# A change to a kernel

A Trainium2 kernel in raw Bass. Each change is traced through the code before it is run; then its result is given, and at the end why.

## The inputs

From the reference program:

~~~python
kernel_name = 'mk_lm_tower_d4_tok_ids256_r4_b9722d'
~~~

The reference program's inputs, by name, type and shape:

~~~text
x: int32 [4, 512]
mask_BSS_b0_1: bool [4, 512, 512]
fside_BSS_rel_dist: float32 [4, 512, 512]
L0_tok_atom_embed: float32 [100, 64]
L0_tok_neighbor_embed: float32 [100, 64]
L0_tok_w_rd: float32 [64]
L0_tok_w1: float32 [128, 64]
L0_tok_b1: float32 [64]
L0_tok_gamma: float32 [64]
L0_tok_beta: float32 [64]
L0_tok_w2: float32 [64, 64]
L0_tok_b2: float32 [64]
L0_attn_Wks: float32 [8, 64, 32]
L0_attn_Wqs: float32 [8, 64, 32]
L0_attn_Wvs: float32 [8, 64, 64]
L0_attn_Wo: float32 [8, 64, 64]
L0_ffn_gate_w: float32 [64, 16]
L0_ffn_gate_b: float32 [16]
L0_ffn_w1: float32 [16, 64, 128]
L0_ffn_b1: float32 [16, 128]
L0_ffn_w2: float32 [16, 128, 64]
L0_ffn_b2: float32 [16, 64]
L0_ffn_gamma: float32 [64]
L0_ffn_beta: float32 [64]
L1_attn_Wq: float32 [64, 64]
L1_attn_Wk: float32 [64, 64]
L1_attn_Wv: float32 [64, 64]
L1_ffn_W_gat: float32 [64, 16]
L1_ffn_att_src: float32 [4, 4]
L1_ffn_att_dst: float32 [4, 4]
L1_ffn_b_gat: float32 [16]
L1_ffn_ln_gamma: float32 [16]
L1_ffn_ln_beta: float32 [16]
L1_ffn_W1: float32 [4, 64, 128]
L1_ffn_b1: float32 [4, 128]
L1_ffn_W2: float32 [4, 128, 64]
L1_ffn_b2: float32 [4, 64]
L1_ffn_edge_index: int32 [2, 262144]
L2_attn_W_qkv: float32 [192, 64]
L2_attn_b_qkv: float32 [192]
L2_attn_kln_w: float32 [16, 1, 4]
L2_attn_kln_b: float32 [16, 1, 4]
L2_attn_vln_w: float32 [16, 1, 4]
L2_attn_vln_b: float32 [16, 1, 4]
L2_attn_W_proj: float32 [64, 64]
L2_attn_b_proj: float32 [64]
L2_ffn_router_w: float32 [8, 64]
L2_ffn_w1: float32 [8, 64, 64]
L2_ffn_b1: float32 [8, 64]
L2_ffn_w2: float32 [8, 64, 64]
L2_ffn_b2: float32 [8, 64]
L3_attn_Q: float32 [8, 32, 64]
L3_attn_K: float32 [8, 32, 64]
L3_attn_VO: float32 [8, 64, 64]
L3_ffn_ln1_w: float32 [64]
L3_ffn_ln2_w: float32 [64]
L3_ffn_wq: float32 [64, 64]
L3_ffn_wk: float32 [32, 64]
L3_ffn_wv: float32 [32, 64]
L3_ffn_wo: float32 [64, 64]
L3_ffn_router_w: float32 [8, 64]
L3_ffn_w1: float32 [8, 170, 64]
L3_ffn_w2: float32 [8, 64, 170]
L3_ffn_w3: float32 [8, 170, 64]
~~~

## The kernel

This version passes the check below. Parts that the changes do not touch are left out, as marked.

~~~python
from contextlib import ExitStack, contextmanager
import numpy as np
import concourse.bass as bass
from concourse import mybir
F32 = mybir.dt.float32
BF16 = mybir.dt.bfloat16
I32 = mybir.dt.int32
F8 = mybir.dt.float8e4
U8 = mybir.dt.uint8
U32 = mybir.dt.uint32
ALU = mybir.AluOpType
ACT = mybir.ActivationFunctionType
AX = mybir.AxisListType
P = 128
B, S, D = 4, 512, 64
NT = B * S // P
TB = S // P
N = B * S
# ... lines 19 to 23 left out
class Signal:
    def __init__(self, ctx, nc, name):
        self.sem = ctx.enter_context(nc.semaphore(name))
        self.count = 0
class Tally:
    def __init__(self, signal, start, per=0, i=0):
        self.s, self.start, self.per, self.i, self.k = signal, start, per, i, 0
# ... lines 31 to 35 left out
def bc(ap, axis, n):
    shape = list(ap.shape)
    shape.insert(axis, n)
    return ap.unsqueeze(axis).to_broadcast(shape)
# ... lines 40 to 42 left out
    at = {}
    a = 0
    for n, w in CONSTS.items():
        at[n] = out[:, a:a + w]
# ... lines 47 to 76 left out
def _program(nc, T, out, ctx):
    def sb(name, shape, dt=F32):
        return ctx.enter_context(nc.sbuf_tensor(name, shape, dt))
# ... lines 80 to 85 left out
    PS = ctx.enter_context(nc.psum_tensor("PS", [P, 8, 512], F32))
    PSh = PS[:].rearrange("p b n -> p (b n)").bitcast(BF16).rearrange("p (b n) -> p b n", b=8)
    @contextmanager
    def stage(pe=0, act=0, dve=0, pool=0, trips=1):
        per = lambda n: n if trips > 1 else 0
# ... lines 91 to 100 left out
        for s, n in marks:
            assert any(t.k for t, _ in made if t.s is s) == bool(n), s.sem
            for t, _ in made:
                assert t.s is not s or t.k in (0, n), (s.sem.name, t.k, n)
# ... lines 105 to 108 left out
    XT = XT2[0:D, :]
# ... lines 110 to 113 left out
    C, a = {}, 0
    for n, w in CONSTS.items():
        C[n] = Cc[:, a:a + w]
        a += w
    W = {}
# ... lines 119 to 134 left out
    ident = C["ident"]
    def flat(t):
        return t[:].rearrange("p a b -> p (a b)")
    def transposed(src, dst, width=D):
        with stage(pe=NT, act=4) as (block, tallies):
            @block.tensor
            def _(eng):
                pe, _, _, _ = tallies()
                for t in range(NT):
                    cols = slice((t % 4) * P, (t % 4 + 1) * P)
                    if width == 2 * D:
                        nc.tensor.matmul(PS[0:D, t // 4, cols], src[:, t, :], ident, start=True, stop=True)
                        nc.tensor.matmul(PS[D:2 * D, t // 4, cols], src[:, t, :], ident, start=True, stop=True, skip_group_check=True).then_inc(pe.up(), 1)
                    else:
                        nc.tensor.transpose(PS[0:width, t // 4, cols], src[:, t, :], ident).then_inc(pe.up(), 1)
            @block.scalar
            def _(eng):
                pe, act, _, _ = tallies()
                for c in range(4):
                    eng.wait_ge(tensor_done.sem, pe.at(4 * c + 4))
                    nc.scalar.copy(dst[:, c * 512:(c + 1) * 512], PS[0:width, c, :]).then_inc(act.up(), 1)
    def normalised(src, dst, eps=LN_EPS, center=True, gamma=None, beta=None, turned=None, act_fn=None, eps_out=None):
        n = 5 + 3 * center + (gamma is not None) + (beta is not None)
        with stage(act=1 + (act_fn is not None), dve=n - 0) as (block, tallies):
# ... lines 159 to 182 left out
            def _(eng):
                _, act, dve, _ = tallies()
                eng.wait_ge(vector_done.sem, dve.at(3 + 3 * center))
                nc.scalar.activation(st[:, 3, :], st[:, 2, :], ACT.Sqrt).then_inc(act.up(), 1)
                if act_fn is not None:
                    eng.wait_ge(vector_done.sem, dve.at(n))
                    nc.scalar.activation(dst[:], dst[:], act_fn).then_inc(act.up(), 1)
        if turned is not None:
            transposed(dst, turned, turned.shape[0])
    def projected(srcs, width, dst, bias=None, add=None):
        per_bank = 8
        nb = NT // per_bank
        with stage(pe=NT, dve=nb) as (block, tallies):
# ... lines 196 to 204 left out
            def _(eng):
                pe, _, dve, _ = tallies()
                for c in range(nb):
# ... lines 208 to 210 left out
                    if add is not None:
                        nc.vector.tensor_tensor(dst[:, tiles, :], p, add[:, tiles, :], ALU.add).then_inc(dve.up(), 1)
                    elif bias is not None:
                        nc.vector.tensor_tensor(dst[:, tiles, :], p, bc(bias, 1, per_bank), ALU.add).then_inc(dve.up(), 1)
                    else:
                        nc.vector.tensor_copy(dst[:, tiles, :], p).then_inc(dve.up(), 1)
    def summed(dst, x, y):
        with stage(dve=1) as (block, tallies):
            @block.vector
            def _(eng):
                _, _, dve, _ = tallies()
                nc.vector.tensor_tensor(dst[:], x[:], y[:], ALU.add).then_inc(dve.up(), 1)
    arena = sb("arena", [P, 15360])
    def part(at, shape, dt=F32, rows=P):
# ... lines 225 to 232 left out
    identh = sb("identh", [P, P], BF16)
    causalh = sb("causalh", [P, 2, P], BF16)
    QT = part(0, [3, S])
    KT = part(1536, [3, S])
# ... lines 237 to 266 left out
    def softmax_attention(nh, G, batch, project, vo_src, vo_of, values, dst, scale, ones=1.0, causal=False, rope=None):
# ... lines 268 to 292 left out
        bank = lambda u: 2 * (number[u] % 3)
        base = {x: x.count for x in (vo_turned, vo_ready, proj_done, roped, qk_ready, rows_done, max_done, split_done, max_turned, max_ready, cols_done,
                                     exp_done, mixed, ctx_ready, heads_out, norm_step, heads_normed, heads_added)}
        at = lambda signal, k: base[signal] + k + 1
# ... lines 297 to 311 left out
        with nc.Block() as block:
            @block.tensor
            def _(eng):
# ... lines 315 to 320 left out
                def proj(g):
# ... lines 322 to 420 left out
            def _(eng):
# ... lines 422 to 428 left out
                def maxima(g):
                    eng.wait_ge(max_turned.sem, at(max_turned, g))
                    nc.scalar.copy(MT[:, g % 2, :], PSh[:, bank(("T", g, 0)), 0:S]).then_inc(max_ready.sem, 1)
# ... lines 432 to 438 left out
                for s, (g, c) in enumerate(steps):
                    for p in range(NPAIR):
                        a = bank(("B", s, p))
                        eng.wait_ge(cols_done.sem, at(cols_done, s * NPAIR + p))
                        nc.scalar.activation(PT[:, s % 2, p, :, queries(c)], PS[:, a:a + 2, queries(c)], ACT.Exp, scale=scale).then_inc(exp_done.sem, 1)
# ... lines 444 to 451 left out
            def _(eng):
# ... lines 453 to 459 left out
                v.tensor_scalar(VO[:, :, D:D + 1].rearrange("p a b -> p (a b)"), C["last"].to_broadcast([P, 4]), ones, None, ALU.mult).then_inc(vo_ready.sem, 1)
# ... lines 461 to 463 left out
                def turned_pairs(g):
                    for k in range(PU):
                        a = bank(("P", g, k))
                        to = (QT, KT)[k]
# ... lines 468 to 470 left out
                        v.tensor_tensor(to[:, g % 3, :], PS[:, a, :], rope[0], ALU.mult).then_inc(roped.sem, 1)
# ... lines 472 to 524 left out
            def _(eng):
                def turned_pairs(g):
                    for k in range(PU):
                        to = (QT, KT)[k]
                        eng.wait_ge(roped.sem, at(roped, 2 * (PU * g + k) + 1))
                        nc.gpsimd.tensor_tensor(to[:, g % 3, :], to[:, g % 3, :], RS[:, k, :], ALU.add).then_inc(qk_ready.sem, 1)
# ... lines 531 to 559 left out
    turned = Signal(ctx, nc, "keys_turned")
# ... lines 561 to 566 left out
    def linear_attention(G, batch, project, vo_src, vo_of, values, dst, eps):
# ... lines 568 to 583 left out
        bank = lambda u: 2 * (number[u] % 3)
        base = {x: x.count for x in (vo_turned, vo_ready, proj_done, elu_part, qk_ready, diag_done, masked, turned, keys_ready, state_done, state_ready,
                                     mixed, ctx_ready, heads_out, norm_step, heads_normed, heads_added)}
        at = lambda signal, k: base[signal] + k + 1
# ... lines 588 to 600 left out
        with nc.Block() as block:
# ... lines 602 to 606 left out
            def _(eng):
# ... lines 608 to 613 left out
                def proj(g):
# ... lines 615 to 631 left out
                def turn(g):
# ... lines 633 to 635 left out
                    ins.then_inc(turned.sem, 1)
# ... lines 637 to 688 left out
            def _(eng):
                def elu(g):
# ... lines 691 to 696 left out
                    for k in range(2):
                        eng.wait_ge(elu_part.sem, at(elu_part, 4 * g + k))
                        nc.scalar.activation(EE[:, k, :], EE[:, k, :], ACT.Exp, scale=-1.0).then_inc(elu_part.sem, 1)
                for g in range(min(2, G)):
                    elu(g)
                for g in range(G):
                    a = bank(("T", g, 0))
                    eng.wait_ge(turned.sem, at(turned, g))
# ... lines 705 to 713 left out
            def _(eng):
# ... lines 715 to 719 left out
                v.tensor_copy(VO[:, :, D:D + 1].rearrange("p a b -> p (a b)"), C["last"].to_broadcast([P, 4])).then_inc(vo_ready.sem, 1)
                eng.wait_ge(vo_turned.sem, at(vo_turned, 0))
                v.tensor_copy(VO[:, 0:NV // 2, 0:D], PS[:, 7, 0:NV // 2 * D].rearrange("p (n d) -> p n d", d=D)).then_inc(vo_ready.sem, 1)
                def elu(g):
                    a = bank(("P", g, 0))
                    for k, to in ((0, QT), (1, KT)):
                        eng.wait_ge(elu_part.sem, at(elu_part, 4 * g + 2 + k))
                        v.scalar_tensor_tensor(out=to[:, g % 3, :], in0=PS[:, a + k, :], scalar=1.0, in1=EE[:, k, :], op0=ALU.add, op1=ALU.max).then_inc(qk_ready.sem, 1)
                def outs(g):
                    for p in range(2):
# ... lines 730 to 735 left out
                        v.tensor_scalar(oden[:], o[:, :, :, D], eps, None, ALU.add).then_inc(norm_step.sem, 1)
# ... lines 737 to 746 left out
                for g in range(G):
                    for p in range(2):
                        a = bank(("D", g, p))
                        eng.wait_ge(diag_done.sem, at(diag_done, 2 * g + p))
                        v.tensor_tensor(AT[:, p].rearrange("p j c n -> p (j c) n"), PS[:, a:a + 2, :].rearrange("p j (c n) -> p (j c) n", n=P), bc(C["lower"], 1, 2 * TB), ALU.mult).then_inc(masked.sem, 1)
# ... lines 752 to 772 left out
    def weight_products(pairs, dst, split):
        with stage(pe=1, act=1) as (block, tallies):
# ... lines 775 to 781 left out
            def _(eng):
                pe, act, _, _ = tallies()
                eng.wait_ge(tensor_done.sem, pe.at(1))
                nc.scalar.copy(dst[:, 0:len(pairs) * D], PS[0:D, 0, 0:len(pairs) * D]).then_inc(act.up(), 1)
# ... lines 786 to 796 left out
    GT2 = sb("GT2", [P, N], BF16)
# ... lines 798 to 810 left out
    def experts(E, T, rows, w1, w2, act_fn, gate, base, dst, b1=None, w3=None, b2=None, store=False):
        tiles = [(b, i) for b in range(B) for i in range(T)]
# ... lines 813 to 823 left out
        with nc.Block() as block:
            if store:
                @block.sync
                def _(eng):
                    for b in range(B):
                        eng.wait_ge(out_added.sem, a0 + b + 1)
                        eng.dma_start(out[b].rearrange("(t p) d -> p t d", p=P), dst[:, b * TB:(b + 1) * TB, :]).then_inc(written.sem, 16)
                    eng.wait_ge(written.sem, 16 * B)
            @block.tensor
            def _(eng):
# ... lines 834 to 844 left out
                def gates(n):
# ... lines 846 to 852 left out
                def down(n):
# ... lines 854 to 862 left out
                    nc.tensor.matmul(PS[half(i), out_bank(b), :], w2(i), HG[0:rows, n % 4, :],
                                     start=first, stop=i >= T - 2, skip_group_check=True).then_inc(down_done.sem, 1)
# ... lines 865 to 881 left out
            def _(eng):
                for n in range(U + LAG):
                    if n < U:
# ... lines 885 to 891 left out
                        bias = b1(i) if b1 else 0.0
                        nc.scalar.activation(HA[0:rows, n % 3, :], PS[0:rows, up_bank(n), :], act_fn, bias=bias).then_inc(hidden_done.sem, 1)
# ... lines 894 to 900 left out
            def _(eng):
                for n in range(U + LAG + 2):
# ... lines 903 to 917 left out
                    if LAG + 1 <= n < U + LAG + 1 and tiles[n - LAG - 1][1] == T - 1:
# ... lines 919 to 921 left out
                        nc.vector.tensor_tensor(dst[:, y, :], PS[:, out_bank(b), 0:TB * D].rearrange("p (t d) -> p t d", d=D), base[:, y, :], ALU.add).then_inc(out_added.sem, 1)
# ... lines 923 to 926 left out
    def features(w, srcs_T, dst, scale=None, bias=None):
        rows = dst.shape[0]
        with stage(pe=4, act=4) as (block, tallies):
            @block.tensor
            def _(eng):
                pe, _, _, _ = tallies()
                for c in range(4):
                    terms = w(c) if callable(w) else [(w, srcs_T[:, c * S:(c + 1) * S])]
                    for j, (l, r) in enumerate(terms):
                        ins = nc.tensor.matmul(PS[0:rows, c, :], l, r, start=(j == 0), stop=(j == len(terms) - 1))
                    ins.then_inc(pe.up(), 1)
            @block.scalar
            def _(eng):
                pe, act, _, _ = tallies()
                for c in range(4):
                    eng.wait_ge(tensor_done.sem, pe.at(c + 1))
                    nc.scalar.activation(dst[:, c * S:(c + 1) * S], PS[0:rows, c, :], ACT.Identity,
                                         bias=0.0 if bias is None else bias, scale=1.0 if scale is None else scale).then_inc(act.up(), 1)
# ... lines 945 to 950 left out
    ET = sb("ET", [D, N])
    Y = sb("Y", [P, NT, D])
    R = sb("R", [P, NT, D])
# ... lines 954 to 957 left out
    row = lambda n: W["r_" + n][:]
# ... lines 959 to 975 left out
    one = sb("one", [P, 1], I32)
# ... lines 977 to 1022 left out
    def opening():
        with nc.Block() as block:
# ... lines 1025 to 1036 left out
            def _(eng):
                v = nc.gpsimd
                eng.wait_ge(first_in.sem, 16 * (2 + len(FIRST)))
                v.tensor_copy(identh[:], ident).then_inc(made.sem, 1)
                v.tensor_scalar(notident[:], ident, -1.0, 1.0, ALU.mult, ALU.add).then_inc(made.sem, 1)
                v.tensor_copy(pickh[:], C["pick"]).then_inc(made.sem, 1)
                v.tensor_copy(causalh[:, 0, :], C["causal"]).then_inc(made.sem, 1)
                v.tensor_scalar(causalh[:, 1, :], C["lower"], -1.0, -NEG, ALU.add, ALU.mult).then_inc(made.sem, 1)
# ... lines 1045 to 1060 left out
            def _(eng):
# ... lines 1062 to 1098 left out
                v.tensor_scalar(OH[:], ids[:], C["col"][0:ATOMS], None, ALU.is_equal).then_inc(ids_hot.sem, 1)
# ... lines 1100 to 1157 left out
                v.tensor_tensor(own_bins, PS[:, 7, 0:LOWS * 4].rearrange("p (w c e) -> p w c e", c=4, e=4), C["quad"].unsqueeze(1).unsqueeze(3).to_broadcast([P, 16, 4, 4]), ALU.mult).then_inc(folded.sem, 1)
# ... lines 1159 to 1163 left out
            def _(eng):
# ... lines 1165 to 1178 left out
                def joint(t):
# ... lines 1180 to 1184 left out
                    nc.tensor.matmul(o, ET[:, t * P:(t + 1) * P], w("tok_w1a"), start=True, stop=False)
# ... lines 1186 to 1188 left out
                def turn(t):
# ... lines 1190 to 1193 left out
                    ins = nc.tensor.transpose(PS[0:D, t // TB, (t % TB) * P:(t % TB + 1) * P], X[:, t, :], ident)
                    if t % TB == TB - 1:
                        ins.then_inc(lit_turned.sem, 1)
                def token(t):
# ... lines 1198 to 1201 left out
                    ins = nc.tensor.matmul(PS[:, 4 + t // 8, (t % 8) * D:(t % 8 + 1) * D], XT[:, t * P:(t + 1) * P], w("tok_w2"), start=True, stop=True)
# ... lines 1203 to 1236 left out
                for b in range(2):
                    nc.tensor.matmul(PS[b * D:(b + 1) * D, 6, 0:NT], bins, C["bins"][:, b * NT:(b + 1) * NT], start=True, stop=True,
                                     skip_group_check=bool(b)).then_inc(hit_done.sem, 1)
            @block.scalar
            def _(eng):
# ... lines 1242 to 1245 left out
                for c in range(4):
                    eng.wait_ge(embedded.sem, c + 1)
                    nc.scalar.copy(ET[:, c * S:(c + 1) * S], PS[0:D, c, :]).then_inc(embed_out.sem, 1)
# ... lines 1249 to 1252 left out
                for b in range(B):
                    eng.wait_ge(near_summed.sem, b + 1)
                    nc.scalar.activation(NF[:, b * S:(b + 1) * S], PS[0:D, b, :], ACT.Identity, bias=0.0, scale=w("w_rd")).then_inc(near_copied.sem, 1)
                eng.wait_ge(spread_out.sem, 6)
                nc.scalar.activation(st[:, 3, :], st[:, 2, :], ACT.Sqrt).then_inc(rooted.sem, 1)
                eng.wait_ge(spread_out.sem, 10)
                nc.scalar.activation(X[:], X[:], ACT.Silu).then_inc(lit.sem, 1)
                for c in range(4):
                    eng.wait_ge(lit_turned.sem, c + 1)
                    nc.scalar.copy(XT[:, c * S:(c + 1) * S], PS[0:D, c, :]).then_inc(lit_copied.sem, 1)
    opening()
    picked = lambda e, n: pickh[:, e:e + 1].to_broadcast([P, n])
    one_gate = lambda e: [(slice(0, P), picked(e, P))]
    norm_steps = [Signal(ctx, nc, "norm_steps_q%d" % q) for q in range(4)]
    norm_roots = [Signal(ctx, nc, "norm_squares_and_roots_q%d" % q) for q in range(4)]
# ... lines 1268 to 1273 stand in the diff
    turned_copied = Signal(ctx, nc, "turned_copied")
    quarter_projected = Signal(ctx, nc, "quarter_projected")
    projection_out = Signal(ctx, nc, "projection_out")
    quarter_gates = Signal(ctx, nc, "quarter_gates_turned")
    gates_copied = Signal(ctx, nc, "gates_copied")
    class Norm:
        def __init__(self, src, dst, eps=LN_EPS, center=True, gamma=None, beta=None, plus=None):
            self.src, self.dst, self.eps, self.center, self.gamma, self.beta, self.plus = src, dst, eps, center, gamma, beta, plus
            self.done = (5 if center else 3) + (gamma is not None) + (beta is not None)
            self.steps = self.done + (plus is not None)
    def entry(norms=(), turned=None, proj=(), gates=None, products=None, scales=(), late=False):
        quarter = lambda q: slice(q * TB, (q + 1) * TB)
        first = [sum(m.steps for m in norms[:i]) for i in range(len(norms))]
        NS = sum(m.steps for m in norms)
        nv, na = [s.count for s in norm_steps], [s.count for s in norm_roots]
        gv, ga = [s.count for s in gate_steps], [s.count for s in gate_exps]
        p0, c0 = products_done.count, products_copied.count
        t0, x0, q0, o0 = tiles_turned.count, turned_copied.count, quarter_projected.count, projection_out.count
        y0, z0, w0 = quarter_gates.count, gates_copied.count, weights_scaled.count
        rows = None if turned is None else turned.shape[0]
        out = norms[-1].dst if norms else None
        ready = first[-1] + norms[-1].done if norms else 0
        when = [{}, {}]
        place = lambda j, t, n: PS[:, 4 + 2 * j + t // 8, t % 8 * proj[j][1]:(t % 8 + n) * proj[j][1]]
        with nc.Block() as block:
            if late:
                @block.sync
                def _(eng):
                    eng.wait_ge(late_in.sem, 16 * len(LATE))
            @block.vector
            def _(eng):
                v = nc.vector
                def norm(m, i, q):
                    own, tq = norm_steps[q], quarter(q)
                    base = nv[q] + first[norms.index(m)]
                    root = na[q] + 2 * norms.index(m)
# ... lines 1310 to 1323 left out
                    elif k == 4:
                        v.tensor_tensor(m.dst[:, tq], tA[:, tq] if m.center else x, bc(st[:, 3, tq], 2, D), ALU.mult).then_inc(own.sem, 1)
                    elif k == 5 and m.gamma is not None:
                        v.tensor_tensor(m.dst[:, tq], m.dst[:, tq], bc(m.gamma, 1, TB), ALU.mult).then_inc(own.sem, 1)
                    elif k == 6 and m.beta is not None:
                        v.tensor_tensor(m.dst[:, tq], m.dst[:, tq], bc(m.beta, 1, TB), ALU.add).then_inc(own.sem, 1)
                    else:
                        s, l, r = m.plus
                        v.tensor_tensor(s[:, tq], l[:, tq], r[:, tq], ALU.add).then_inc(own.sem, 1)
                def projection(h):
                    eng.wait_ge(quarter_projected.sem, q0 + 2 * h + 2)
                    for j, (_, width, dst, bias) in enumerate(proj):
                        p = place(j, 8 * h, 8).rearrange("p (t n) -> p t n", n=width)
                        if bias is None:
                            v.tensor_copy(dst[:, 8 * h:8 * h + 8], p).then_inc(projection_out.sem, 1)
                        else:
                            v.tensor_tensor(dst[:, 8 * h:8 * h + 8], p, bc(bias, 1, 8), ALU.add).then_inc(projection_out.sem, 1)
                for w_, by in scales:
                    v.tensor_scalar(w_, w_, by, None, ALU.mult).then_inc(weights_scaled.sem, 1)
                for k in range(NS + 3):
                    for q in reversed(range(4)):
                        if 0 <= k - q < NS:
                            n = max(i for i in range(len(norms)) if first[i] <= k - q)
                            norm(norms[n], k - q - first[n], q)
                if products is not None and products[2] is not None:
                    eng.wait_ge(products_copied.sem, c0 + 1)
                    d = products[1][:, 0:len(products[0]) * D]
                    v.tensor_scalar(d, d, products[2], None, ALU.mult).then_inc(weights_scaled.sem, 1)
                if gates is None:
                    if proj:
# ... lines 1354 to 1356 left out
                E, eps = gates
                W_ = max(E, 8)
                EX = tB[:, :, 0:E]
                half = lambda h: slice(8 * h, 8 * h + 8)
# ... lines 1361 to 1367 left out
                def tops(h):
                    a = half(h)
                    if proj:
                        eng.wait_ge(projection_out.sem, o0 + len(proj) * (h + 1))
# ... lines 1372 to 1379 left out
                    if eps is not None:
# ... lines 1381 to 1384 left out
                    when[h]["first"] = did(h, v.tensor_tensor(G16[:, a, 0:E], bc(C["hi"][:, 0:E], 1, 8), bc(posf[:, a, 0], 2, E), ALU.is_equal))
                    when[h]["second"] = did(h, v.tensor_tensor(M16[:, a, 0:E], bc(C["hi"][:, 0:E], 1, 8), bc(posf[:, a, 1], 2, E), ALU.is_equal))
                def chain(h, i):
# ... lines 1388 to 1390 left out
                    if i == 0:
                        if eps is not None:
                            eng.wait_ge(gate_exps[h].sem, ga[h] + 2)
                            when[h]["sum"] = did(h, v.reduce_sum(g2[:, 3, a], EX[:, a], axis=AX.X))
                    elif i == 1:
                        if eps is not None:
                            after(h, when[h]["sum"])
                            when[h]["sum"] = did(h, v.scalar_tensor_tensor(out=g2[:, 2, a], in0=g2[:, 3, a], scalar=eps, in1=g2[:, 1, a], op0=ALU.mult, op1=ALU.add))
                    elif i == 2:
                        if eps is not None:
# ... lines 1401 to 1419 left out
                        when[h]["both"] = did(h, v.tensor_tensor(g, g, m, ALU.add))
# ... lines 1421 to 1425 left out
                        when[h]["both"] = did(h, v.tensor_tensor(g, g, term((i - 8) // 2), ALU.subtract))
                for h in range(2):
                    if proj:
                        projection(h)
                    tops(h)
                for i in range(13):
                    for h in (0, 1):
                        if 0 <= i - h < 12:
# ... lines 1434 to 1441 stand in the diff
                for k in range(NS + 3):
                    for q in reversed(range(4)):
                        if not 0 <= k - q < NS:
                            continue
                        n = max(i for i in range(len(norms)) if first[i] <= k - q)
                        m, i, tq = norms[n], k - q - first[n], quarter(q)
                        energy = 2 if m.center else 0
                        if i == energy:
                            if m.center or n:
                                eng.wait_ge(norm_steps[q].sem, nv[q] + first[n] + i)
                            nc.scalar.activation(tB[:, tq], tA[:, tq] if m.center else m.src[:, tq], ACT.Square).then_inc(norm_roots[q].sem, 1)
# ... lines 1453 to 1458 stand in the diff
                        nc.scalar.copy(turned[:, q * S:(q + 1) * S], PS[0:rows, q, :]).then_inc(turned_copied.sem, 1)
                if gates is None:
                    return
                for h in range(2):
                    a = slice(8 * h, 8 * h + 8)
                    eng.wait_ge(gate_steps[h].sem, when[h]["apart"])
                    nc.scalar.activation(g2[:, 1, a], g2[:, 0, a], ACT.Exp).then_inc(gate_exps[h].sem, 1)
# ... lines 1466 to 1472 stand in the diff
            def _(eng):
                def turn(q):
# ... lines 1475 to 1488 stand in the diff
                    ins.then_inc(products_done.sem, 1)
                for q in range(5):
                    if turned is not None and q < 4:
                        turn(q)
                    if proj and q >= 1:
                        project(q - 1)
                if gates is None:
                    return
                if turned is not None:
                    eng.wait_ge(turned_copied.sem, x0 + 4)
                for h in range(2):
                    eng.wait_ge(gate_steps[h].sem, gate_steps[h].count)
                    for q in (2 * h, 2 * h + 1):
                        for t in range(q * TB, (q + 1) * TB):
                            for r in range(2):
                                ins = nc.tensor.matmul(PS[r * D:(r + 1) * D, q, (t - q * TB) * P:(t - q * TB + 1) * P], G3[:, t, :], identh[:], start=True, stop=True, skip_group_check=bool(r))
                        ins.then_inc(quarter_gates.sem, 1)
        for q in range(4):
            norm_steps[q].count += NS
            norm_roots[q].count += 2 * len(norms)
        for h in range(2):
# ... lines 1510 to 1516 stand in the diff
        def project(g, k, j):
            b, n = divmod(g, 2)
            return [(slice(0, P), w("a0_wqk")[j * D:(j + 1) * D, n * P:(n + 1) * P], XT2[j * D:(j + 1) * D, b * S:(b + 1) * S])]
        linear_attention(2 * B, lambda g, j: g // 2, project, MV[:], lambda g, p: 2 * (g % 2) + p, X, H, 1e-9)
    def l0_ffn():
        entry([Norm(H, X)], turned=XT2[:], proj=[(w("f0_gate"), 16, L16, row("f0_gate_b"))], gates=(16, None), late=True)
        experts(16, 16, P, lambda e: w("f0_w1")[:, e // 2 * P:(e // 2 + 1) * P], lambda e: w("f0_w2")[:, e * D:(e + 1) * D],
                ACT.Relu, one_gate, X, Y, b1=lambda e: w("f0_b1")[:, e:e + 1], b2=b2h[:, 0])
    def l1_attn():
        entry([Norm(Y, X, gamma=row("f0_gamma"), beta=row("f0_beta"), plus=(H, H, X)), Norm(H, X)], turned=XT2[:])
        def project(g, k, j):
            return [(slice(r * D, (r + 1) * D), w("a1_w" + "qk"[j])[r * D:(r + 1) * D], XT2[r * D:(r + 1) * D, (2 * g + r) * S:(2 * g + r + 1) * S]) for r in range(2)]
# ... lines 1529 to 1580 left out
    def graph_nodes():
        h4 = lambda: R[:, :, 0:16].rearrange("p t (h e) -> p t h e", e=4)
        steps = []
        for k, name in ((0, "g_att_src"), (1, "g_att_dst")):
            steps.append(lambda v, name=name: v.tensor_tensor(R[:, :, 0:16], hn[:], bc(row(name), 1, NT), ALU.mult))
            steps.append(lambda v, k=k: v.reduce_sum(anode[:, k], h4(), axis=AX.X))
        for tab, src, n in ((tabS, hn[:], HV), (tabD, anode[:, 1], 4)):
            src, rest = src.rearrange("p t v -> p v t"), R[:, :, 0:n].rearrange("p t v -> p v t")
# ... lines 1589 to 1610 left out
    def counted(eng, n, trips, span, f, base=0):
# ... lines 1612 to 1620 left out
        per = 4
# ... lines 1622 to 1636 left out
    def graph_peaks():
        vector_steps([lambda v: v.reduce_max(peak[:, 0:4], anode[:, 0].rearrange("p t h -> p h t"), axis=AX.X),
                      lambda v: v.memset(ones8[:], 1.0)])
        with stage(pe=2, dve=4) as (block, tallies):
            @block.tensor
            def _(eng):
                pe, _, dve, _ = tallies()
                nc.tensor.transpose(PS[0:6, 0, 0:P], peak[:, 0:6], ident).then_inc(pe.up(), 1)
# ... lines 1645 to 1647 left out
            def _(eng):
# ... lines 1649 to 1652 left out
                nc.vector.tensor_scalar(peakT[0:6, 8:14], ident[0:6, 0:6], peakT[0:6, 0:1], None, ALU.mult).then_inc(dve.up(), 1)
# ... lines 1654 to 1659 left out
        at = bass.ds(t * C4, C4) if not isinstance(t, int) else slice(t * C4, (t + 1) * C4)
# ... lines 1661 to 1668 left out
    def split_keys(eng, v, i, done):
        at = bass.ds(i * 16, 16) if not isinstance(i, int) else slice(i * 16, i * 16 + 16)
# ... lines 1671 to 1676 left out
        for k, dst in enumerate((srclo, srchi, dstlo, dsthi)):
            v.tensor_copy(dst[:, at], parts_i[:, k]).then_inc(split.sem, 1)
        eng.wait_ge(split.sem, done + 9)
    def graph_start():
# ... lines 1681 to 1692 left out
        with nc.Block() as block:
            @block.tensor
            def _(eng):
                eng.matmul(PS[:, 4, 0:16 * SV], OHd[:, 1, 0, :], spread[:, 0, 0].rearrange("p h v -> p (h v)"),
                           start=True, stop=True, skip_group_check=True).then_inc(g_tensor.sem, LAG * PS_)
# ... lines 1698 to 1706 left out
    def graph_sums():
# ... lines 1708 to 1712 left out
        with nc.Block() as block:
# ... lines 1714 to 1741 left out
            def _(eng):
                def f(i):
                    for s in range(4):
# ... lines 1745 to 1748 left out
                        nc.scalar.activation(vals[:, (s - 1) % 2, :, HV:SV], sm[5], ACT.Exp).then_inc(g_scalar.sem, 1)
# ... lines 1750 to 1810 left out
    def l1_ffn():
# ... lines 1812 to 1818 left out
        with stage(dve=13, act=2) as (block, tallies):
# ... lines 1820 to 1842 left out
            def _(eng):
                _, act, dve, _ = tallies()
                eng.wait_ge(vector_done.sem, dve.at(7))
                nc.scalar.activation(sg[:, 1], sg[:, 0], ACT.Exp).then_inc(act.up(), 1)
                eng.wait_ge(vector_done.sem, dve.at(8))
                nc.scalar.activation(sl[:, 1], sl[:, 0], ACT.Exp).then_inc(act.up(), 1)
        own = R[:, :, 0:16]
# ... lines 1850 to 1869 left out
        with stage(act=1) as (block, tallies):
            @block.scalar
            def _(eng):
                _, act, _, _ = tallies()
                nc.scalar.activation(st[:, 2, :], s1, ACT.Sqrt).then_inc(act.up(), 1)
# ... lines 1875 to 1882 left out
        entry(gates=(4, None))
        experts(4, 4, P, lambda e: w("f1_w1")[:, e // 2 * P:(e // 2 + 1) * P], lambda e: w("f1_w2")[:, e * D:(e + 1) * D],
                ACT.Gelu, one_gate, H, H, b1=lambda e: w("f1_b1")[:, e:e + 1], b2=b2h[:, 1])
    def channel_norm(Z, gamma, beta, eps=1e-5):
# ... lines 1887 to 1889 left out
        with stage(act=1, dve=11) as (block, tallies):
            @block.vector
            def _(eng):
# ... lines 1893 to 1904 left out
                step(v.tensor_scalar(chan[:, 2, :], chan[:, 2, :], eps, None, ALU.add))
# ... lines 1906 to 1910 left out
            def _(eng):
                _, act, dve, _ = tallies()
                eng.wait_ge(vector_done.sem, dve.at(6))
                nc.scalar.activation(chan[:, 2, :], chan[:, 1, :], ACT.Sqrt).then_inc(act.up(), 1)
    chan = sb("chan", [P, 3, NT * 16])
    def l2_attn():
        entry([Norm(H, X)], turned=XT2[:], proj=[(w("a2_wk"), D, Y, row("a2_bk")), (w("a2_wv"), D, R, row("a2_bv"))])
        channel_norm(Y, row("a2_kln_w"), row("a2_kln_b"))
        channel_norm(R, row("a2_vln_w"), row("a2_vln_b"))
        with stage(pe=1, dve=1) as (block, tallies):
            @block.tensor
            def _(eng):
                pe, _, _, _ = tallies()
                for b in range(B):
                    for t in range(TB):
                        ins = nc.tensor.matmul(PS[0:D, 0, b * D:(b + 1) * D], Y[:, b * TB + t, :], R[:, b * TB + t, :], start=(t == 0), stop=(t == TB - 1))
                ins.then_inc(pe.up(), 1)
            @block.vector
            def _(eng):
# ... lines 1930 to 1936 stand in the diff
        with stage(act=1, dve=2) as (block, tallies):
            @block.scalar
            def _(eng):
                _, act, _, _ = tallies()
                nc.scalar.activation(Y[:], Y[:], ACT.Gelu).then_inc(act.up(), 1)
            @block.vector
# ... lines 1943 to 1948 left out
    def l2_ffn():
        entry([Norm(H, X, plus=(H, H, X))], turned=XT2[:], proj=[(w("f2_router"), 8, L16[:, :, 0:8], None)], gates=(8, None))
        experts(8, 4, P, lambda g: w("f2_w1")[:, g // 2 * P:(g // 2 + 1) * P], lambda g: w("f2_w2")[:, g * D:(g + 1) * D],
                ACT.Gelu, lambda g: [(slice(j * D, (j + 1) * D), picked(2 * g + j, D)) for j in range(2)], H, H, b1=lambda g: w("f2_b1")[:, g:g + 1], b2=b2h[:, 2])
    def l3_attn():
        entry([Norm(H, X)], turned=XT2[:])
        def project(g, k, j):
            b, n = divmod(g, 2)
            return [(slice(0, P), w("a3_wqk")[j * D:(j + 1) * D, n * P:(n + 1) * P], XT2[j * D:(j + 1) * D, b * S:(b + 1) * S])]
        softmax_attention(4, 2 * B, lambda g, j: g // 2, project, w("a3_vo"), lambda g, p: 2 * (g % 2) + p, X, H, 1.0 / 8.0)
    def l3_ffn():
        entry([Norm(H, X), Norm(X, R, eps=1e-6, center=False)], turned=XT2[:],
              products=([(w("f3_wv")[:, (h // 2) * D:(h // 2 + 1) * D], w("f3_wo")[:, h * D:(h + 1) * D]) for h in range(4)], MV, w("f3_ln1")[0:D]),
              scales=[(w("f3_wq"), w("f3_ln1")), (w("f3_wk"), w("f3_ln1"))])
        def project(g, k, j):
            return [(slice(0, P), w("f3_w" + "qk"[k])[j * D:(j + 1) * D], XT2[j * D:(j + 1) * D, g * S:(g + 1) * S])]
        softmax_attention(4, B, lambda g, j: g, project, MV[:, 0:4 * D], lambda g, p: p, R, X, 0.25,
                          causal=(causalh[:, 0, :], causalh[:, 1, :]), rope=(C["cos"], C["sin"]))
        entry([Norm(X, R, eps=1e-6, center=False, gamma=row("f3_ln2"), plus=(Y, H, X))], turned=XT2[:],
              proj=[(w("f3_router"), 8, L16[:, :, 0:8], None)], gates=(8, 1e-9))
        F = 114
        experts(8, 12, F, lambda i: w("f3_w1")[:, i // 2 * F:(i // 2 + 1) * F], lambda i: w("f3_w2")[:, i * D:(i + 1) * D], ACT.Silu,
                lambda i: [(slice(0, F), w("f3_spans").bitcast(BF16)[:, i * F:(i + 1) * F])], Y, Y, w3=lambda i: w("f3_w3")[:, i // 2 * F:(i // 2 + 1) * F], store=True)
# ... lines 1972 to 1979 left out
def laid_out(i):
# ... lines 1981 to 1984 left out
    o["ids"] = g("x").astype(np.int32).reshape(N)
    pairs = lambda a: np.ascontiguousarray(a.reshape(B, S, TB, P).transpose(3, 0, 2, 1).reshape(P, NT, S))
    o["rel"] = pairs(g("fside_BSS_rel_dist"))
    o["adj"] = pairs(g("mask_BSS_b0_1").view(np.uint8)).view(np.int32)
    ex = lambda a: a.transpose(1, 0, 2).reshape(a.shape[1], -1)
    over = lambda *a: np.concatenate(a if len(a) > 1 else a * 2, axis=0)
    thrice = lambda a: np.tile(np.pad(a, ((0, 16 - a.shape[0]), (0, 0))), (3, 1))
    halves = lambda a: ex(a.reshape(a.shape[0] // 2, 2 * D, -1))
    W = {}
    R = {}
    W["atom_embed"], W["neighbor_embed"] = g("L0_tok_atom_embed"), g("L0_tok_neighbor_embed")
    W["w_rd"] = g("L0_tok_w_rd")[:, None]
    W["tok_w1a"], W["tok_w1b"], W["tok_w2"] = g("L0_tok_w1")[:D], g("L0_tok_w1")[D:], g("L0_tok_w2")
# ... lines 1998 to 2017 stand in the diff
    W["a3_wqk"] = over(*(g("L3_attn_" + n).transpose(2, 0, 1).reshape(D, -1) for n in "QK"))
    W["a3_vo"] = ex(g("L3_attn_VO"))
    HD = 16
    swap = np.r_[HD // 2:HD, 0:HD // 2]
    def rope_rows(w, heads, each):
        w = np.repeat(w.reshape(heads, HD, D), each, axis=0)
        z = np.zeros((2, 4, KD, D), np.float32)
        z[0, :, :HD], z[1, :, :HD] = w, w[:, swap]
        return over(z[0].reshape(P, D).T, z[1].reshape(P, D).T)
    W["f3_wq"], W["f3_wk"] = rope_rows(g("L3_ffn_wq"), 4, 1), rope_rows(g("L3_ffn_wk"), 2, 2)
# ... lines 2028 to 2034 stand in the diff
    W["f3_w2"] = ex(rows(g("L3_ffn_w2").transpose(0, 2, 1)))
# ... lines 2036 to 2042 stand in the diff
    W["f1_w1"], W["f1_w2"], W["f1_b1"], W["f1_b2"] = halves(g("L1_ffn_W1")), ex(g("L1_ffn_W2")), g("L1_ffn_b1").T, thrice(g("L1_ffn_b2"))
    o["edges"] = g("L1_ffn_edge_index").astype(np.int32).reshape(2, P, EDGES // P)
    o |= {"w_" + n: a for n, a in W.items()}
    o |= {"r_" + n: a for n, a in R.items()}
    return {n: np.ascontiguousarray(a) for n, a in o.items()}
def kernel(**inputs):
# ... lines 2049 to 2052 left out
    T = {n: nc.dram_tensor("in_" + n, list(a.shape), mybir.dt.from_np(a.dtype), kind="ExternalInput").ap() for n, a in arrays.items()}
# ... lines 2054 to 2057 left out
~~~

## The check

Each version is built for the chip and then run in the instruction-level simulator with its race detector on. The run must end, and the outputs must be finite and agree with the reference within bounds. A version can fail by a data race, a semaphore race, a deadlock, NaN or inf, wrong values, a read of memory that it has not written, or a refusal by the build. The simulator fills memory that was never written with NaN and refuses most reads of bytes that still belong to an earlier tile.

## Change 1, to the kernel above

~~~diff
--- before.py
+++ after.py
@@ -1268,6 +1268,8 @@
     gate_steps = [Signal(ctx, nc, "gate_steps_h%d" % h) for h in range(2)]
     gate_exps = [Signal(ctx, nc, "gate_exps_h%d" % h) for h in range(2)]
     weights_scaled = Signal(ctx, nc, "weights_scaled")
+    table_set = Signal(ctx, nc, "table_set")
+    idle = sb("idle", [P, 2])
     products_done = Signal(ctx, nc, "products_done")
     products_copied = Signal(ctx, nc, "products_copied")
     tiles_turned = Signal(ctx, nc, "tiles_turned")
@@ -1434,8 +1436,13 @@
                             chain(h, i - h)
                 for h in range(2):
                     gate_steps[h].count = count[h]
+                for q in (1, 3):
+                    eng.wait_ge(quarter_gates.sem, y0 + q + 1)
+                    v.tensor_copy(GT2[:, q * S:(q + 1) * S], PS[:, q, :]).then_inc(gates_copied.sem, 1)
             @block.scalar
             def _(eng):
+                if norms:
+                    nc.scalar.activation(idle[:, 0:1], C["eps"][:, 0:1], ACT.Sqrt).then_inc(table_set.sem, 1)
                 if products is not None:
                     eng.wait_ge(products_done.sem, p0 + 1)
                     nc.scalar.copy(products[1][:, 0:len(products[0]) * D], PS[0:D, 7, 0:len(products[0]) * D]).then_inc(products_copied.sem, 1)
@@ -1453,6 +1460,8 @@
                         if i == energy + 1:
                             eng.wait_ge(norm_steps[q].sem, nv[q] + first[n] + i)
                             nc.scalar.activation(st[:, 3, tq], st[:, 2, tq], ACT.Sqrt, bias=C["eps"][:, 0:1] if m.eps == LN_EPS else C["eps"][:, 1:2], scale=1.0 / D).then_inc(norm_roots[q].sem, 1)
+                if gates is not None:
+                    nc.scalar.activation(idle[:, 1:2], C["eps"][:, 0:1], ACT.Exp).then_inc(table_set.sem, 1)
                 if turned is not None:
                     for q in range(4):
                         eng.wait_ge(tiles_turned.sem, t0 + q + 1)
@@ -1466,7 +1475,7 @@
                     if gates[1] is not None:
                         eng.wait_ge(gate_steps[h].sem, when[h]["rest"])
                         nc.scalar.activation(tB[:, a, 0:gates[0]], tB[:, a, 0:gates[0]], ACT.Exp).then_inc(gate_exps[h].sem, 1)
-                for q in range(4):
+                for q in (0, 2):
                     eng.wait_ge(quarter_gates.sem, y0 + q + 1)
                     nc.scalar.copy(GT2[:, q * S:(q + 1) * S], PS[:, q, :]).then_inc(gates_copied.sem, 1)
             @block.tensor
@@ -1475,14 +1484,20 @@
                     eng.wait_ge(norm_steps[q].sem, nv[q] + ready)
                     for t in range(q * TB, (q + 1) * TB):
                         for r in range(rows // D):
-                            ins = nc.tensor.matmul(PS[r * D:(r + 1) * D, q, (t - q * TB) * P:(t - q * TB + 1) * P], out[:, t, :], ident, start=True, stop=True, skip_group_check=bool(r))
+                            to = PS[r * D:(r + 1) * D, q, (t - q * TB) * P:(t - q * TB + 1) * P]
+                            ins = (nc.tensor.matmul(to, out[:, t, :], ident, start=True, stop=True, skip_group_check=True) if r
+                                   else nc.tensor.transpose(to, out[:, t, :], ident))
                     ins.then_inc(tiles_turned.sem, 1)
                 def project(q):
                     eng.wait_ge(turned_copied.sem, x0 + q + 1)
                     for t in range(q * TB, (q + 1) * TB):
                         for j, (w_, width, _, _) in enumerate(proj):
-                            ins = nc.tensor.matmul(place(j, t, 1), turned[0:D, t * P:(t + 1) * P], w_, start=True, stop=True)
+                            r = slice((t % 2) * D, (t % 2 + 1) * D)
+                            ins = nc.tensor.matmul(place(j, t, 1), turned[r, t * P:(t + 1) * P], w_[r], start=True, stop=True, skip_group_check=True)
                     ins.then_inc(quarter_projected.sem, 1)
+                if norms:
+                    for _ in range(8 + 8 * len(norms)):
+                        nc.tensor.matmul(PS[:, 6, :], identh[:], bc(identh[:], 1, TB), start=True, stop=True, skip_group_check=True)
                 if products is not None:
                     for n, (l, r) in enumerate(products[0]):
                         ins = nc.tensor.matmul(PS[0:D, 7, n * D:(n + 1) * D], l, r, start=True, stop=True)
@@ -1510,7 +1525,7 @@
             gate_exps[h].count += 0 if gates is None else 1 + (gates[1] is not None)
         for signal, k in ((weights_scaled, len(scales) + (products is not None and products[2] is not None)), (products_done, int(products is not None)),
                           (products_copied, int(products is not None)), (tiles_turned, 4 if turned is not None else 0), (turned_copied, 4 if turned is not None else 0),
-                          (quarter_projected, 4 if proj else 0), (projection_out, 2 * len(proj)), (quarter_gates, 4 if gates else 0), (gates_copied, 4 if gates else 0)):
+                          (table_set, bool(norms) + (gates is not None)), (quarter_projected, 4 if proj else 0), (projection_out, 2 * len(proj)), (quarter_gates, 4 if gates else 0), (gates_copied, 4 if gates else 0)):
             signal.count += k
     def l0_attn():
         entry([Norm(H, X)], turned=XT2[:], products=([(w("a0_wvT")[:, h * D:(h + 1) * D], w("a0_wo")[:, h * D:(h + 1) * D]) for h in range(8)], MV, None))
@@ -1930,7 +1945,7 @@
                 pe, _, dve, _ = tallies()
                 eng.wait_ge(tensor_done.sem, pe.at(1))
                 nc.vector.tensor_tensor(KVm[:], PS[0:D, 0, 0:B * D].rearrange("p (b n) -> p b n", n=D), bc(C["heads"][0:D], 1, B), ALU.mult).then_inc(dve.up(), 1)
-        features(w("a2_wq"), XT, ET[:], bias=w("a2_bq"))
+        features(w("a2_wq")[0:D], XT, ET[:], bias=w("a2_bq"))
         projected([(ET, lambda t: KVm[:, t // TB, :])], D, Y, add=X)
         transposed(Y, ET)
         projected([(ET, w("a2_wp"))], D, Y, bias=row("a2_bp"))
@@ -1998,20 +2013,20 @@
     R["tok_b1"], R["tok_gamma"], R["tok_beta"], R["tok_b2"] = g("L0_tok_b1"), g("L0_tok_gamma"), g("L0_tok_beta"), g("L0_tok_b2")
     W["a0_wqk"], W["a0_wo"] = over(ex(g("L0_attn_Wqs")), ex(g("L0_attn_Wks"))), ex(g("L0_attn_Wo"))
     W["a0_wvT"] = ex(g("L0_attn_Wvs").transpose(0, 2, 1))
-    W["f0_gate"], R["f0_gate_b"] = g("L0_ffn_gate_w"), g("L0_ffn_gate_b")
+    W["f0_gate"], R["f0_gate_b"] = over(g("L0_ffn_gate_w")), g("L0_ffn_gate_b")
     W["f0_w1"], W["f0_w2"], W["f0_b1"], W["f0_b2"] = halves(g("L0_ffn_w1")), ex(g("L0_ffn_w2")), g("L0_ffn_b1").T, thrice(g("L0_ffn_b2"))
     R["f0_gamma"], R["f0_beta"] = g("L0_ffn_gamma"), g("L0_ffn_beta")
     W["a1_wq"], W["a1_wk"], W["a1_wv"] = over(g("L1_attn_Wq").T), over(g("L1_attn_Wk").T), g("L1_attn_Wv").T
     qkv = g("L2_attn_W_qkv").reshape(16, 3, 4, D)
     bq = g("L2_attn_b_qkv").reshape(16, 3, 4)
     for n, k in (("q", 0), ("k", 1), ("v", 2)):
-        W["a2_w" + n] = qkv[:, k].reshape(D, D).T
+        W["a2_w" + n] = over(qkv[:, k].reshape(D, D).T)
     W["a2_bq"] = bq[:, 0].reshape(D, 1)
     R["a2_bk"], R["a2_bv"] = bq[:, 1].reshape(D), bq[:, 2].reshape(D)
     for n in ("kln_w", "kln_b", "vln_w", "vln_b"):
         R["a2_" + n] = g("L2_attn_" + n).reshape(D)
     W["a2_wp"], R["a2_bp"] = g("L2_attn_W_proj").T, g("L2_attn_b_proj")
-    W["f2_router"] = g("L2_ffn_router_w").T
+    W["f2_router"] = over(g("L2_ffn_router_w").T)
     W["f2_w1"], W["f2_b2"] = halves(g("L2_ffn_w1").reshape(4, 2, D, D).transpose(0, 2, 1, 3).reshape(4, D, 2 * D)), thrice(g("L2_ffn_b2"))
     W["f2_w2"] = g("L2_ffn_w2").reshape(4, P, D).transpose(1, 0, 2).reshape(P, 4 * D)
     W["f2_b1"] = g("L2_ffn_b1").reshape(4, P).T
@@ -2028,7 +2043,7 @@
     W["f3_wv"] = g("L3_ffn_wv").reshape(2, HD, D).transpose(1, 0, 2).reshape(HD, 2 * D)
     W["f3_wo"] = g("L3_ffn_wo").reshape(D, 4, HD).transpose(2, 1, 0).reshape(HD, 4 * D)
     W["f3_ln1"], R["f3_ln2"] = over(g("L3_ffn_ln1_w")[:, None]), g("L3_ffn_ln2_w")
-    W["f3_router"] = g("L3_ffn_router_w").T
+    W["f3_router"] = over(g("L3_ffn_router_w").T)
     NF, F = 12, 114
     rows = lambda a: np.pad(a.reshape(-1, D), ((0, NF * F - 8 * 170), (0, 0))).reshape(NF, F, D)
     W["f3_w1"], W["f3_w3"] = (halves(rows(g("L3_ffn_" + n)).transpose(0, 2, 1)) for n in ("w1", "w3"))
@@ -2036,7 +2051,7 @@
     r = np.arange(P)[:, None]
     span = (r % 16 == np.arange(NF * F)[None, :] // 170) & (r % D < 48)
     W["f3_spans"] = np.where(span, 0x3F80, 0).astype(np.uint16).view(np.float32)
-    W["g_w"] = g("L1_ffn_W_gat")
+    W["g_w"] = over(g("L1_ffn_W_gat"))
     R["g_att_src"], R["g_att_dst"] = g("L1_ffn_att_src").reshape(16), g("L1_ffn_att_dst").reshape(16)
     for n in ("b_gat", "ln_gamma", "ln_beta"):
         R["g_" + n] = g("L1_ffn_" + n)
~~~

### Trace

1. The hunks in order.
- New signal `table_set` and SBUF tile `idle` [128, 2] F32.
- Vector takes the GT2 copies for q = 1, 3 (banks 1, 3).
- Scalar gets a Sqrt into `idle[:, 0:1]` at block start when there are norms.
- Scalar gets an Exp into `idle[:, 1:2]` after the norms when there are gates.
- Scalar keeps the GT2 copies for q = 0, 2.
- `turn` uses `transpose` for r = 0 and a matmul for r = 1.
- `project` alternates rows 0:64 and 64:128 of `turned` and `w_`.
- Tensor gets 8 + 8·len(norms) matmuls into bank 6.
- `table_set` joins the count list.
- `a2_wq` is cut to `[0:D]` in `features`.
- `over` is applied to f0_gate, the three a2_w matrices, f2_router, f3_router and g_w.

2. GT2 copies. Tensor raises `quarter_gates` once per q, in order 0, 1, 2, 3. Vector's first copy waits for y0+2 and reads bank 1; its second waits for y0+4 and reads bank 3. Scalar waits for y0+1 (bank 0) and y0+3 (bank 2). Can Tensor be writing a bank that is being read? At y0+2 Tensor moves on to banks 2 and 3, while Vector is in bank 1 and Scalar at most in bank 0. At y0+3 Scalar reads bank 2 while Tensor writes bank 3. The banks are disjoint in every combination. The increment sits on the last matmul of a quarter, and the Trainium skill (TensorE) states that matmuls complete in program order, so the whole bank has landed. GT2 destinations are disjoint 512-column slices. `tensor_copy` from F32 PSUM to BF16 SBUF is legal on Vector.

3. Does the move create a cycle? Tensor waits for `gate_steps[h].count`, which Vector reaches in the chain loop before its new copies. `gate_steps[h].count = count[h]` is still set before Tensor's body is traced. Vector's copies then wait only on Tensor, and Tensor waits on nothing after them. With `gates` None, Vector's return is in unprinted lines 1354 to 1356, but the printed code after them unpacks `E, eps = gates`, which could not run on None. The new loop is therefore reached only with gates. No cycle.

4. `gates_copied` now has two incrementing engines and still totals 4. No printed line waits on an intermediate value of it, so no wait can be met by the wrong increment.

5. Table preloads. `C["eps"][:, 0:1]` is already read as a bias by the same engine in `entry`, so its bytes are present. Sqrt of a positive eps and Exp of a small number are finite. `idle` is written on ScalarE alone and never read. `table_set` is never waited on; its count grows by `bool(norms) + (gates is not None)`, which matches one or two increments. The 8 bytes per partition of growth are small.

6. Transpose in `turn`. For q = 0, t = 0, r = 0 the target is PS[0:64, 0, 0:128], F32; the source is `out[:, 0, :]`, F32 [128, 64]; `ident` is F32. The opening's `turn` has the same form and types. r = 1 writes PS[64:128, 0, 0:128] with start=True. Could its clearing of bits damage the first half? The skill (PSUM) says `first_mm` clears bits, not data, and only in the written quadrants; nothing accumulates here. The values are the same as before.

7. Warm-up matmuls. For one norm there are 16, for two norms 24. `identh[:]` is BF16 [128, 128]; `bc(identh[:], 1, TB)` is [128, 4, 128], 512 moving columns, the limit, into 2 KiB of bank 6. Is the three-dimensional moving operand acceptable against a two-dimensional output of 512? Element counts match; no printed line shows a shape check beyond that. This stays a small build risk. `identh` is written in `opening` on GpSimd, in an earlier Block.

8. Does someone else use bank 6 in the same block? Only `place(1, t, n)`: banks 6 and 7 for `l2_attn`, whose second projection has width 64. Its first write, t = 0 to bank 6 columns 0:64, comes later on the same engine, and matmuls land in issue order. Vector reads bank 6 only after `quarter_projected` reaches q0+2, so all warm-ups have landed. Products use bank 7. Each projection has start=True, so no identity data is added. Every printed norms entry has `turned`, so incrementing matmuls follow the warm-ups. Closed for data.

9. `project` by hand. t = 0: rows 0:64 of `turned` and `w_`; t = 1: rows 64:128; t = 15: rows 64:128. Are rows 64:128 of `turned` filled? Each printed call with norms passes `XT2[:]`, rows = 128, `turn` loops r over 0, 1, and Scalar copies `PS[0:rows, q, :]`. Both halves hold the same transpose. Both operands start at partition 64 for odd t.

10. Is `w_[64:128]` present for each projection? f0_gate, a2_wk, a2_wv, f2_router and f3_router each get `over`, where a single argument is taken twice along axis 0, giving [128, n]. g_w gets it too; its use is in unprinted lines. Tiles get their shape from unprinted loading lines, while the DRAM inputs take `a.shape`. Doubling rows does not lengthen a partition's row. a2_wq also becomes 128 rows, and its printed user is cut back to `[0:D]`, matching K = 64 of XT. Contraction over one half alone gives the full product, not twice it.

11. Row tiles. t = 0 (rows 0:64) and t = 1 (rows 64:128) both write 128 output partitions of bank 4, columns 0:16 and 16:32 for f0_gate. The skill (PSUM) warns that writes of different row tiles to one bank × quadrant at once raise `PSUM_COLLISION` on the chip, and nothing here separates them. This is a true hardware hazard. Does the check see it? Both writes are on one engine's queue, to disjoint columns, and the skill gives matmul start and end as monotone. A detector that orders accesses by engine queue and semaphores would find them ordered; one that models row-tile overlap would report a bank conflict. The printed lines do not settle which.

12. Weighing. Semaphore values, table loads, doubled weights and bank 6 all close. The riskiest new access is the alternating row-tile write to one bank in `project`; for values it closes by the disjoint `place(j, t, 1)` columns and by in-order completion on TensorE. A bank conflict report is the leading alternative, then a shape refusal of the warm-up. The forecast is a pass, with that hazard as the reservation.

Verdict before the run: it passes the check (chance of passing: 75 in 100).

### Result

The version failed with a data race.

~~~text
PsumBankConflict: PSUM bank conflict (core 0): PE WRITE(PS) and the earlier PE WRITE(PS) both use PSUM bank 4, partitions 0-31, and nothing orders them: the earlier instruction is PE instruction #1255 and engine PE is only synchronized with PE instructions through #1246. PSUM collision: two Tensor Engine matmuls from different row tiles (stationary operands at SBUF partitions 0 and 64, tiling mode 64x128) write the same PSUM bank quadrant (partitions 0-127 and 0-127) without ordering. The PE array runs different row tiles of one tiling mode concurrently; on trn2 this is NRT error 1004 (PSUM_COLLISION) at 4 or more fp32 columns per matmul and silently wrong sums at 1-2 columns.
Prior Instruction I-3060 :  PE Matmult wait:S[turned_copied]>=5 out=[dt.float32@PS_set+2048:[[4096, 128], [1, 16]]] in=[dt.float32@f0_gate_sb_set:[[16, 64], [1, 16]], dt.float32@XT2_set:[[2048, 64], [1, 128]]] start_tensor_calc=True stop_tensor_calc=True tile_size=(64, 128) tile_position=(0, 0) 
Current Instruction I-3061 :  PE Matmult out=[dt.float32@PS_set+2064:[[4096, 128], [1, 16]]] in=[dt.float32@f0_gate_sb_set+1024:[[16, 64], [1, 16]], dt.float32@XT2_set+131200:[[2048, 64], [1, 128]]] start_tensor_calc=True stop_tensor_calc=True tile_size=(64, 128) tile_position=(64, 0) 
~~~

## Trying a fix

Step 11 found this fault. PE #1255 (I-3060, row tile 0) and I-3061 (row tile 64) are t = 8q and t = 8q + 1 of `project` for `f0_gate`, in bank 4. Each bank needs one row tile; `t // 8` and `j` pick the bank, so they can pick the half.

~~~diff
--- before.py
+++ after.py
@@ -1493,5 +1493,5 @@
                     for t in range(q * TB, (q + 1) * TB):
                         for j, (w_, width, _, _) in enumerate(proj):
-                            r = slice((t % 2) * D, (t % 2 + 1) * D)
+                            r = slice((t // 8 + j) % 2 * D, ((t // 8 + j) % 2 + 1) * D)
                             ins = nc.tensor.matmul(place(j, t, 1), turned[r, t * P:(t + 1) * P], w_[r], start=True, stop=True, skip_group_check=True)
                     ins.then_inc(quarter_projected.sem, 1)
~~~

Bank 4 now takes only row tile 0 and bank 5 only 64; with two projections bank 6 takes 64 and bank 7 takes 0. Adjacent matmuls on different row tiles therefore hit different banks. Output addresses, semaphore counts and Vector's waits stay as they were. Both halves hold equal data, so values hold. The remaining risk is a later fault that this one hid, such as the unprinted use of `g_w` or the warm-up beside `l2_attn` in bank 6. Chance of passing: 86 in 100.

The patched version passed the check.

The run confirms that with one row tile per bank the conflict is gone; the patched version was not run on a chip. The message's pair is not "t = 8q and t = 8q + 1": quarters start at 4q, and its wait for 5 gives q = 0, so t = 0 and 1. The patch cures the fault. "Each bank needs one row tile" is stricter than the rule: two row tiles may use one bank in different quadrants, or one after the other with a wait between them. The patch gives up the even-odd alternation with one projection, which changes halves once, at t = 8.

## Why change 1 failed

The rule of step 11 decides: row tiles of one tiling mode run concurrently, so software must not let their writes to one bank × quadrant overlap in time: it places them apart or orders them with a wait or an explicit drain. Before the change every `project` matmul read `turned[0:D, ...]`, a single row tile, for which queue order was enough. A chip would be harmed, since each of these matmuls writes at least 8 fp32 columns. Neither version was run on one here.

The trace in hindsight. Step 11 found the exact pair, bank and columns and called it "a true hardware hazard", then left open whether the check sees it. Step 12 closed it "by the disjoint `place(j, t, 1)` columns and by in-order completion on TensorE". Neither closes it. Row-tile collisions arise between writes into one bank × quadrant without shared bytes, so the guard has to go by bank × quadrant, not by address. In-order completion does not exclude overlap: matmuls on different row tiles can be in flight together. The stated check also lists races, so a known PSUM collision should have outweighed a guess that the detector follows queue order.

Step 6 has a gap as well. It considers only cleared bits for the r = 0 and r = 1 writes. What keeps the writes themselves apart is that they go to different quadrants, partitions 0-63 and 64-127, which are different column tiles. They also share one row position, with all 128 partitions of `out[:, t, :]` as contraction.

Step 8, on the warm-ups in bank 6, holds, and the patched version kept them and passed.

To carry over. When a change moves matmul operands to another start partition to use a second row tile, list the bank × quadrant of the output of each matmul, neighbouring or not, that no wait or explicit drain separates from the moved ones. Disjoint columns and TensorE queue order do not separate two row tiles of one tiling mode in one bank × quadrant.
